# A change to a kernel

A Trainium2 kernel in raw Bass. Each change is traced through the code before it is run; then its result is given, and at the end why.

## The inputs

From the reference program:

~~~python
kernel_name = 'mk_hybrid_d1_jaxref_r4_1c4de5'
~~~

The reference program's inputs, by name, type and shape:

~~~text
L0_attn_a_x: float32 [1, 2048, 512]
L0_attn_a_w_project: float32 [1536, 512]
L0_attn_a_w_out: float32 [512, 512]
L0_attn_b_time_decay: float32 [512]
L0_attn_b_time_first: float32 [512]
L0_attn_b_time_mix_k: float32 [1, 1, 512]
L0_attn_b_time_mix_v: float32 [1, 1, 512]
L0_attn_b_time_mix_r: float32 [1, 1, 512]
L0_attn_b_key_w: float32 [512, 512]
L0_attn_b_value_w: float32 [512, 512]
L0_attn_b_receptance_w: float32 [512, 512]
L0_attn_b_output_w: float32 [512, 512]
L0_ffn_gate_w: float32 [512, 32]
L0_ffn_w_gate: float32 [32, 512, 352]
L0_ffn_w_up: float32 [32, 512, 352]
L0_ffn_w_down: float32 [32, 352, 512]
L0_ffn_sw_gate: float32 [512, 704]
L0_ffn_sw_up: float32 [512, 704]
L0_ffn_sw_down: float32 [704, 512]
~~~

## The kernel

This version passes the check below. Parts that the changes do not touch are left out, as marked.

~~~python
import math
from contextlib import ExitStack
import numpy as np
import concourse.bass as bass
from concourse import mybir
F32 = mybir.dt.float32
F32R = mybir.dt.float32r
BF16 = mybir.dt.bfloat16
I32 = mybir.dt.int32
U32 = mybir.dt.uint32
ALU = mybir.AluOpType
ACT = mybir.ActivationFunctionType
AX = mybir.AxisListType
P = 128
T = 2048
D = 512
KD = D // P
NT = T // P
# ... lines 19 to 26 left out
class Chain:
    def __init__(self, eng, sem):
        self.eng, self.sem, self.n = eng, sem, 0
    def step(self, instruction):
        instruction.then_inc(self.sem, 1)
        self.n += 1
    def wait(self):
        self.eng.wait_ge(self.sem, self.n)
    def link(self, instruction):
        self.step(instruction)
        self.wait()
class Kernel:
    def __init__(self, nc):
        self.nc, self.sems = nc, []
    def sem(self, name):
        self.sems.append(self.nc.alloc_semaphore(name=name))
        return self.sems[-1]
# ... lines 44 to 47 left out
    def dram(self, name, shape, dt=F32):
        return self.nc.dram_tensor(name, shape, dt, kind="Internal").ap()
# ... lines 50 to 63 left out
    def vector_stats(self, chain, b, x, tile_loaded=None):
# ... lines 65 to 93 left out
def stage_qkv(k, x, wqkv, ident, values, qk_hi, qk_lo):
    nc = k.nc
    with ExitStack() as s:
        def sb(name, shape, dt=F32):
            return s.enter_context(nc.sbuf_tensor(name, shape, dt))
# ... lines 99 to 130 left out
        with nc.Block() as block:
            @block.sync
            def _(sp):
                for t in range(BT):
                    sp.dma_start(x_in[:, t, :], x_rows[:, t, :]).then_inc(x_first[t], 16)
                for i in range(3):
                    sp.dma_start(raw(i), wqkv[:, :, part(i)]).then_inc(w_loaded, 16)
                    sp.wait_ge(w_loaded, 16 * (i + 1))
                for b in range(1, NB):
                    sp.dma_start(x_in[:, b * BT:(b + 1) * BT, :], x_rows[:, b * BT:(b + 1) * BT, :]).then_inc(x_in_sem[b], 16)
                for b in range(NB):
                    for c in range(NQK):
                        n = b * NQK + c
                        sp.wait_ge(hi_ready, n + 1)
                        sp.dma_start(qk_hi[c * P:(c + 1) * P, b * BW:(b + 1) * BW], hi[:, n % NS, :].bitcast(F32)).then_inc(stored[n % NS], 16)
                        sp.wait_ge(lo_ready, n + 1)
                        sp.dma_start(qk_lo[c * P:(c + 1) * P, b * BW:(b + 1) * BW], lo[:, n % NS, :].bitcast(F32)).then_inc(stored[n % NS], 16)
                for i in range(NS):
                    sp.wait_ge(stored[i], 32 * (NB * NQK // NS))
            @block.gpsimd
            def _(pool):
                make_identity(pool, ident, blank, ident_ready)
            @block.scalar
            def _(act):
# ... lines 155 to 185 left out
            def _(v):
# ... lines 187 to 198 left out
                def low_weights(i):
                    v.wait_ge(w_hi_ready, i + 1)
                    v.tensor_tensor(w_lo[:, :, part(i)], raw(i), w_hi[:, :, part(i)].bitcast(F32), ALU.subtract).then_inc(w_lo_ready, 1)
# ... lines 202 to 205 left out
                for b in range(NB):
# ... lines 207 to 211 left out
                    for i in range(PER):
                        if i < NQK:
# ... lines 214 to 217 left out
                            v.tensor_tensor(lo[:, q % NS, :], p_mm[:, (b * PER + i) % 4, :], hi[:, q % NS, :].bitcast(F32), ALU.subtract).then_inc(lo_ready, 1)
# ... lines 219 to 221 left out
            def _(pe):
# ... lines 223 to 259 left out
def stage_attention(k, ident, values, qk_hi, qk_lo, shift_rows, heads_out, x, resid, wo):
# ... lines 261 to 299 left out
    with ExitStack() as s:
        def sb(name, shape, dt=F32):
            return s.enter_context(nc.sbuf_tensor(name, shape, dt))
# ... lines 303 to 320 left out
        N_CONST, N_ROWS_CONST = 2, 2
# ... lines 322 to 363 left out
        def load_first(eng, stack, offset, j):
            at = slice(j * BW, (j + 1) * BW)
            for h in range(HPAIR):
                for part in range(3):
                    source = (qk_hi, qk_hi, qk_lo)[part] if offset == 0 else (qk_hi, qk_lo, qk_hi)[part]
                    eng.dma_start(stack[h][part * HD:(part + 1) * HD, at].bitcast(F32), source[offset + h * HD:offset + (h + 1) * HD, at]).then_inc(first_loaded[j], 16)
        with nc.Block() as block:
            @block.gpsimd
            def _(pool):
                chain = Chain(pool, blank)
                pool.memset(shift[:], 0.0).then_inc(rows_const, 1)
                chain.link(pool.memset(mask[:], 0.0))
                pool.affine_select(out=mask[:, BW - P:BW], in_=mask[:, BW - P:BW], compare_op=ALU.is_ge, fill=MASKED,
                                   base=0, pattern=[[-1, P]], channel_multiplier=1).then_inc(rows_const, 1)
                pool.wait_ge(rows_const, N_ROWS_CONST)
                for i in range(2):
                    for h in range(HPAIR):
                        chain.link(pool.memset(k_stack[i][h][NPART:P, :].bitcast(F32), 1.0))
                    chain.link(pool.memset(v_pair[i][:], 0.0))
                for i in range(2):
                    pool.memset(v_pair[i][:, :, :, HD:HD + 1], 1.0).then_inc(const, 1)
                def take_values(n, i):
                    own = values[:, :, bass.ds(n * HPAIR * HD, HPAIR * HD)]
                    pool.tensor_copy(v_pair[i][:, :, :, 0:HD], own.rearrange("p t (h d) -> p t h d", h=HPAIR)).then_inc(v_ready, 1)
                def pair(n, i, next_loads):
                    if is_first(n):
                        take_values(0, 0)
                    for m in DIAGONAL:
                        pool.wait_ge(probs_ready, n * NSTEP + m + 1)
                        pool.sem_inc(mask_order, 1)
                        pool.affine_select(out=probs[:, m % NPROB, :, 0:P], in_=probs[:, m % NPROB, :, 0:P], compare_op=ALU.is_ge, fill=0.0,
                                           base=0, pattern=[[0, HPAIR], [1, P]], channel_multiplier=-1).then_inc(masked, 1)
                        if m == last_step[0] and not is_last(n):
                            if not is_first(n):
                                pool.wait_ge(probs_free, n * NSTEP + NPROB)
                            take_values(n + 1, 1 - i)
                all_pairs(pool, pair)
            @block.sync
            def _(sp):
                def load_stacks(n, i):
                    for h in range(HPAIR):
                        for part, (q, kk) in enumerate(((qk_hi, qk_hi), (qk_hi, qk_lo), (qk_lo, qk_hi))):
                            dst = slice(part * HD, (part + 1) * HD)
                            sp.dma_start(q_stack[i][h][dst, :].bitcast(F32), q[bass.ds(n * HPAIR * HD + h * HD, HD), :]).then_inc(loaded[i], 16)
                            sp.dma_start(k_stack[i][h][dst, :].bitcast(F32), kk[bass.ds(n * HPAIR * HD + h * HD + D, HD), :]).then_inc(loaded[i], 16)
# ... lines 409 to 446 left out
            def _(act):
                for j in range(NB):
                    load_first(act, k_stack[0], D, j)
                act.wait_ge(const, N_CONST)
# ... lines 451 to 483 left out
            def _(v):
                v.wait_ge(rows_const, N_ROWS_CONST)
                def reduce_unit(n, m, h, ring):
# ... lines 487 to 494 left out
                    else:
                        v.tensor_reduce(part_max[:, h, t % BT, c:c + 1], p_ring[:, ring, 0:w], AX.X, ALU.max).then_inc(rows_free, 1)
                def block_shift(n, j):
                    g = n * NB + j
                    v.wait_ge(rows_free, n * NSTEP * HPAIR + (last_step[j] + 1) * HPAIR)
                    v.tensor_reduce(neg_max[:], part_max[:, :, :, 0:j + 1], AX.X, ALU.max, negate=True).then_inc(chain_max, 1)
# ... lines 501 to 505 left out
                    v.tensor_tensor(shift[:, 1, :], neg_max[:], shift[:, 0, :], ALU.subtract).then_inc(shift_ready, 1)
                def block_out(n, j, ring):
# ... lines 508 to 515 left out
                    v.tensor_tensor(own.rearrange("p t (h d) -> p t h d", h=HPAIR), turned_out[:, :, :, 0:HD],
                                    recip[:].to_broadcast([P, BT, HPAIR, HD]), ALU.mult).then_inc(turned_free, 1)
# ... lines 518 to 540 left out
            def _(pe):
# ... lines 542 to 574 left out
                def turn_shift(n, j, ring):
                    pe.wait_ge(shift_ready, n * NB + j + 1)
                    pe.transpose(p_ring[:, ring, 0:P], shift[:].rearrange("p a t -> p (a t)"), ident).then_inc(shift_turned, 1)
# ... lines 578 to 608 left out
                def pair(n, i, next_loads):
                    if is_first(n):
# ... lines 611 to 619 left out
                        pe.wait_ge(const, N_CONST)
# ... lines 621 to 653 left out
def stage_attn_out(k, w, ident, heads, resid):
    nc = k.nc
    with ExitStack() as s:
        def sb(name, shape, dt=F32):
            return s.enter_context(nc.sbuf_tensor(name, shape, dt))
# ... lines 659 to 667 left out
        with nc.Block() as block:
            @block.scalar
            def _(act):
                def high_heads(t):
                    act.wait_ge(turned, t + 1)
                    if t >= 2:
                        act.wait_ge(product, t - 1)
                    act.activation(heads_hi[:, t % 2, :, :], p_turn[:, t % 2, :, :], ACT.Copy).then_inc(hi_ready, 1)
                act.activation(w_hi[:], w, ACT.Copy).then_inc(w_hi_ready, 1)
                for t in range(NT):
                    high_heads(t)
            @block.vector
            def _(v):
                def low_heads(t):
                    v.wait_ge(hi_ready, t + 1)
                    v.tensor_tensor(heads_lo[:, t % 2, :, :], p_turn[:, t % 2, :, :], heads_hi[:, t % 2, :, :].bitcast(F32), ALU.subtract).then_inc(lo_ready, 1)
                def add_rows(t):
                    place = place_of(t // BT) + t % BT
                    v.wait_ge(product, t + 1)
                    v.tensor_tensor(resid[:, place, :], p_mm[:, t % 2, :], resid[:, place, :], ALU.add).then_inc(added, 1)
                v.wait_ge(w_hi_ready, 1)
                v.tensor_tensor(w_lo[:], w, w_hi[:].bitcast(F32), ALU.subtract).then_inc(w_lo_ready, 1)
                low_heads(0)
                for t in range(NT):
                    if t + 1 < NT:
                        low_heads(t + 1)
                    add_rows(t)
            @block.tensor
            def _(pe):
                def turn(t):
                    if t >= 2:
                        pe.wait_ge(lo_ready, t - 1)
                    for c in range(KD):
                        m = pe.transpose(p_turn[:, t % 2, c, :], heads[:, t, c * P:(c + 1) * P], ident)
                    m.then_inc(turned, 1)
                turn(0)
                pe.wait_ge(w_lo_ready, 1)
                for t in range(NT):
                    if t + 1 < NT:
                        turn(t + 1)
                    pe.wait_ge(lo_ready, t + 1)
                    if t >= 2:
                        pe.wait_ge(added, t - 1)
                    for c in range(KD):
                        pe.matmul(p_mm[:, t % 2, :], heads_hi[:, t % 2, c, :], w_hi[:, c, :], start=(c == 0), stop=False)
                        pe.matmul(p_mm[:, t % 2, :], heads_lo[:, t % 2, c, :], w_hi[:, c, :], start=False, stop=False)
                        m = pe.matmul(p_mm[:, t % 2, :], heads_hi[:, t % 2, c, :], w_lo[:, c, :], start=False, stop=(c == KD - 1))
                    m.then_inc(product, 1)
E = 32
# ... lines 717 to 727 left out
MAX_TILES = max(MIN_TILES * (E - m) + min(m * (T // P), (T * TOPK + (P - 1) * m) // P) for m in range(E + 1) if m * T >= T * TOPK - MIN_TILES * P * (E - m))
TILES = MAX_TILES
PER_TURN = 6
MAX_TURNS = -(-(MAX_TILES - 2) // PER_TURN)
AHEAD = 4
COLUMNS = 2 + MAX_TURNS * PER_TURN + AHEAD + 1
ROWS = T + P
# ... lines 735 to 740 left out
NROWS = 6
def place_of(b):
    return ORDER.index(b) * BT
class FirstExpert:
    def __init__(self, k, scope, name):
        nc = k.nc
        self.ids_in = scope.enter_context(nc.sbuf_tensor(f"{name}_ids_in", [P, NROWS], I32))
        self.ids_out = scope.enter_context(nc.sbuf_tensor(f"{name}_ids_out", [P, NROWS], I32))
        base = -(-nc.sbuf_base // 32) * 32
        self.bytes = 0
        def at(what, shape, dt, offset):
            size = 4 * math.prod(shape[1:])
            self.bytes = max(self.bytes, offset + size)
            return nc.alloc_sbuf_tensor_at(f"{name}_{what}", shape, dt, offset=base + offset), offset + size
        self.raw, end = at("raw", [P, RAW * WORDS], F32, 0)
        self.hi, end = at("hi", [P, SPLIT * WORDS], F32R, end)
        self.rows_in, end = at("rows_in", [P, NROWS, D + E], F32, self.after_up)
        self.lo, end = at("lo", [P, SPLIT * WORDS], F32R, end)
    after_up = 4 * (NT * D + 2 * BT * D + 768 + 2 * KD * (2 * FULL + 1) * P)
class Dispatch:
    def __init__(self, k, scope, name):
# ... lines 762 to 767 stand in the diff
        self.piece_expert = sb("piece_expert", [1, COLUMNS], I32)
        self.tile_expert = sb("tile_expert", [1, COLUMNS], I32)
        self.n_turns = sb("n_turns", [1, 1], I32)
        self.release = sb("release", [1, E], I32)
def stage_router(k, name, ident, resid, source, gate_w, shared_up, shared_down, xn_rows, acc_rows, disp, first, weights):
# ... lines 773 to 776 left out
    with ExitStack() as s:
        def sb(what, shape, dt=F32):
            return s.enter_context(nc.sbuf_tensor(f"{name}_{what}", shape, dt))
# ... lines 780 to 782 left out
        total = sb("total", [P, E])
        tiles_f = sb("tiles_f", [P, E])
# ... lines 785 to 800 left out
        taken_b = sb("taken_b", [P, NT * E], BF16)
        iota_p = sb("iota_p", [P, P])
        iota_t = sb("iota_t", [P, TILES])
        column = sb("column", [P, 2, 2])
        token1 = sb("token1", [P, NT])
# ... lines 806 to 810 left out
        end = sb("end", [P, E])
        place = masked
        picked = taken
        slot_f = sb("slot_f", [P, TOPK, NT])
        slot_i = sb("slot_i", [P, TOPK, NT], I32)
        tile_i = sb("tile_i", [P, TOPK, NT], I32)
        tile_of = sb("tile_of", [P, TOPK, NT])
        row_of = sb("row_of", [P, TOPK, NT])
        NR = 8
        row_hot = sb("row_hot", [P, NR, P], F32R)
# ... lines 821 to 826 stand in the diff
        quotient_i = sb("quotient_i", [P, 4], I32)
        quotient = sb("quotient", [P, 4])
        piece_of = sb("piece_of", [P, 4])
# ... lines 830 to 833 left out
        acc = sb("acc", [P, 2, D])
# ... lines 835 to 837 left out
        p_count = s.enter_context(nc.psum_tensor(f"{name}_p_count", [P, NT, E], F32))
        p_table = s.enter_context(nc.psum_tensor(f"{name}_p_table", [P, TILES], F32))
        with ExitStack() as early:
            def sb_early(what, shape, dt=F32):
                return early.enter_context(nc.sbuf_tensor(f"{name}_{what}", shape, dt))
# ... lines 843 to 847 left out
        xT_lo = sb("xT_lo", [P, KD, BW], F32R)
        gate = sb("gate", [P, 2, BW])
        h = sb("h", [P, 2, BW])
# ... lines 851 to 856 stand in the diff
            return k.sem(f"{name}_{what}")
        gate_loaded, down_loaded = sem("gate_loaded"), sem("down_loaded")
        up_loaded = [sem(f"up_loaded{i}") for i in range(2)]
        up_hi_ready, up_lo_ready, down_hi_ready, down_lo_ready = sem("up_hi_ready"), sem("up_lo_ready"), sem("down_hi_ready"), sem("down_lo_ready")
        consts, pool_steps, steps = sem("consts"), sem("pool_steps"), sem("vector_steps")
# ... lines 862 to 864 left out
        resid_loaded = [sem(f"resid_loaded{b}") for b in range(NB)]
        top_ready, exp_ready, weights_ready, weights_stored = sem("top_ready"), sem("exp_ready"), sem("weights_ready"), sem("weights_stored")
        taken_ready, before_ready, before_read, total_ready = sem("taken_ready"), sem("before_ready"), sem("before_read"), sem("total_ready")
# ... lines 868 to 873 stand in the diff
        first_gathered = sem("first_gathered")
        FIRST = [slice(0, PIECE), slice(PIECE, WORDS)]
        xn_stored, xn_reloaded, spare_stored = [sem(f"xn_stored{i}") for i in range(2)], [sem(f"xn_reloaded{i}") for i in range(2)], sem("spare_stored")
        hots = [(kk, t) for kk in range(TOPK) for t in range(NT)]
        hots_at, n = {}, 0
        for i in range(1, NB):
            for g in range(NG):
                if (i, g) >= (1, 4) and n < len(hots):
                    hots_at[i, g] = (n, min(n + 4, len(hots)))
# ... lines 883 to 889 stand in the diff
            def _(sp):
                if source is not None:
                    resid_in = rows(source)
# ... lines 893 to 898 left out
                for i in range(2):
                    sp.dma_start(wup[i][:], shared_up[:, :, UP_HALF[i]]).then_inc(up_loaded[i], 16)
                xn_out, acc_out = rows(xn_rows[0:T, 0:D]), rows(acc_rows[0:T, :])
# ... lines 902 to 908 stand in the diff
                    if b == 1:
                        sp.wait_ge(up_lo_ready, 1)
                        sp.dma_start(wdown[:, 0:FULL, :], shared_down[0:FULL * P, :].rearrange("(c p) d -> p c d", p=P)).then_inc(down_loaded, 16)
# ... lines 912 to 918 left out
                sp.dma_start(rows(xn_rows[0:T, D:D + E]), weight[:]).then_inc(weights_stored, 16)
                for n in range(NT):
                    t = ORDER[n // BT] * BT + n % BT
                    sp.wait_ge(acc_ready, n + 1)
                    sp.dma_start(acc_out[:, t, :], acc[:, n % 2, :]).then_inc(acc_stored[n % 2], 16)
                    if n == 3 * BT - 1:
                        sp.dma_start(first.raw[:, 0:WORDS], weights[0:1, :, :].rearrange("e p w -> (e p) w")).then_inc(first_loaded, 16)
# ... lines 926 to 932 stand in the diff
                chain = Chain(pool, pool_steps)
                pool.memset(acc[:, 0, :], 0.0).then_inc(consts, 1)
# ... lines 935 to 940 stand in the diff
                pool.iota(iota_e[:], [[1, E]], base=0, channel_multiplier=0, allow_small_or_imprecise_dtypes=True).then_inc(consts, 1)
                pool.iota(iota_p[:], [[1, P]], base=0, channel_multiplier=0, allow_small_or_imprecise_dtypes=True).then_inc(consts, 1)
                pool.iota(iota_t[:], [[1, TILES]], base=0, channel_multiplier=0, allow_small_or_imprecise_dtypes=True).then_inc(consts, 1)
                pool.iota(column[:], [[1, 2], [P, 2]], base=0, channel_multiplier=1, allow_small_or_imprecise_dtypes=True).then_inc(consts, 1)
                pool.iota(spare1[:], [[1, 1]], base=T + 1, channel_multiplier=1, allow_small_or_imprecise_dtypes=True).then_inc(consts, 1)
                pool.iota(token1[:], [[P, NT]], base=1, channel_multiplier=1, allow_small_or_imprecise_dtypes=True).then_inc(consts, 1)
                pool.affine_select(out=before_b[:], in_=zeros_b[:], compare_op=ALU.is_ge, fill=1.0, base=0,
                                   pattern=[[-1, P]], channel_multiplier=1).then_inc(consts, 1)
                for i in range(NB):
                    for f in range(NF):
# ... lines 951 to 955 left out
                            pool.sem_inc(lo_order, 1)
                        rest = hidden_lo[:, f, :] if f < FULL else hidden_hi[TAIL:P, FULL, :]
# ... lines 958 to 964 stand in the diff
                    pool.indirect_dma_start(out=first.rows_in[:, t, :], out_offset=None, in_=xn_rows,
                                            in_offset=bass.IndirectOffsetOnAxis(ap=first.ids_in[:, t:t + 1].bitcast(U32), axis=0)).then_inc(first_gathered, 16)
                pool.wait_ge(first_gathered, 16 * AHEAD)
            @block.scalar
            def _(act):
# ... lines 970 to 1017 left out
                for i in range(NB):
# ... lines 1019 to 1024 left out
                    for f in range(NF):
# ... lines 1026 to 1028 left out
                        if i == NB - 1 and f in (3, 4):
                            act.wait_ge(first_loaded, 16)
                            act.wait_ge(group_done, i * PER + KD)
                            act.activation(first.hi[:, FIRST[f - 3]], first.raw[:, FIRST[f - 3]], ACT.Copy).then_inc(first_hi_ready, 1)
# ... lines 1033 to 1037 left out
            def _(v):
                chain = Chain(v, steps)
                def low_rows(i):
                    for c in range(KD):
                        v.wait_ge(xT_hi_ready, i * KD + c + 1)
                        v.tensor_tensor(xT_lo[:, c, :], p_mm[:, (i * PER + c) % 4, :], xT_hi[:, c, :].bitcast(F32), ALU.subtract).then_inc(xT_lo_ready, 1)
# ... lines 1044 to 1050 left out
                        v.tensor_tensor(h[:, m % 2, :], gate[:, m % 2, :], p_mm[:, (q + 1) % 4, :], ALU.mult).then_inc(h_ready, 1)
                    else:
                        v.tensor_tensor(h[0:TAIL, m % 2, :], gate[TAIL:P, m % 2, :], p_mm[TAIL:P, q % 4, :], ALU.mult).then_inc(h_ready, 1)
# ... lines 1054 to 1060 stand in the diff
                def tile_hots(i, g):
                    for n in range(*hots_at.get((i, g), (0, 0))):
                        kk, t = hots[n]
                        if n >= NR:
                            v.wait_ge(hot_used, n - NR + 1)
                        v.tensor_scalar(tile_hot[:, n % NR, :], iota_t[:], tile_of[:, kk, t:t + 1], token1[:, t:t + 1], ALU.is_equal, ALU.mult).then_inc(tile_hot_ready, 1)
                        v.tensor_scalar(row_hot[:, n % NR, :], iota_p[:], row_of[:, kk, t:t + 1], None, ALU.is_equal).then_inc(row_hot_ready, 1)
                def statistics(first, last, roots):
                    span = slice(first, last)
# ... lines 1070 to 1095 left out
                for i in range(2):
                    v.wait_ge(up_hi_ready, i + 1)
                    v.tensor_tensor(wup_lo[:, :, UP_HALF[i]], wup[i][:], wup_hi[:, :, UP_HALF[i]].bitcast(F32), ALU.subtract).then_inc(up_lo_ready, 1)
                low_rows(0)
                v.wait_ge(down_hi_ready, 1)
                v.tensor_tensor(wdown_lo[:], wdown[:, 0:NF, :], wdown_hi[:].bitcast(F32), ALU.subtract).then_inc(down_lo_ready, 1)
                v.wait_ge(consts, N_CONST)
# ... lines 1103 to 1136 left out
                v.tensor_copy(taken_b[:], taken[:].rearrange("p t e -> p (t e)")).then_inc(taken_ready, 1)
# ... lines 1138 to 1144 left out
                v.tensor_tensor(weight[:], weight[:], weight_sum[:].unsqueeze(2).to_broadcast([P, NT, E]), ALU.mult).then_inc(weights_ready, 1)
# ... lines 1146 to 1148 left out
                v.tensor_copy(place[:], p_count[:]).then_inc(before_read, 1)
# ... lines 1150 to 1176 left out
                v.scalar_tensor_tensor(row_of[:], tile_of[:], -float(P), slot_f[:], ALU.mult, ALU.add).then_inc(slots_ready, 1)
# ... lines 1178 to 1199 left out
                v.tensor_scalar(of_column[:, 3, :], expert_of[:, 2:4], float(E - 1), None, ALU.min).then_inc(columns_ready, 1)
                chain.wait()
                v.sem_inc(columns_ready, 1)
                def read_columns(first, outs):
                    v.wait_ge(column_row_ready, first + 1)
                    for n, out in enumerate(outs):
                        v.tensor_copy(out[:], column_row[:, n * 2 * P:n * 2 * P + COLUMNS]).then_inc(column_row_read, 1)
                for i in range(1, NB):
# ... lines 1208 to 1211 left out
                    for f in range(NF):
# ... lines 1213 to 1225 left out
                        if (i, f) == (1, 5):
# ... lines 1227 to 1229 left out
                            chain.link(v.tensor_scalar(disp.n_turns[:], disp.n_turns[:], 10, None, ALU.arith_shift_right))
                            chain.step(v.memset(disp.release[:, 0:SPLIT], MIN_TILES))
                            chain.link(v.tensor_scalar(disp.release[:, SPLIT:E], end[0:1, 0:E - SPLIT], float(MIN_TILES), None, ALU.add))
                        if (i, f) == (last_hots[0], last_hots[1] // 2 + 1):
                            v.wait_ge(hot_used, len(hots))
                            chain.link(v.tensor_copy(table[:, 0, :], p_table[:]))
                            chain.link(v.tensor_scalar(table[:, 1, :], table[:, 0, :], 0.0, spare1[:], ALU.is_equal, ALU.mult))
                            chain.link(v.tensor_tensor(table[:, 1, :], table[:, 1, :], table[:, 0, :], ALU.add))
                            chain.step(v.tensor_scalar(disp.row_ids[:, TILES:], spare1[:].to_broadcast([P, COLUMNS - TILES]), -1.0, None, ALU.add))
# ... lines 1239 to 1251 stand in the diff
            def _(pe):
                def turn_early(b):
                    pe.wait_ge(normed, (b + 1) * BT)
                    for c in range(KD):
                        if b >= 1:
                            pe.wait_ge(xTf_ready, (b - 1) * KD + c + 1)
                        for t in range(BT):
                            m = pe.transpose(turn_banks[c][:, t * P:(t + 1) * P], xn[:, b % 2 * BT + t, c * P:(c + 1) * P], ident)
# ... lines 1260 to 1284 left out
                def turn(i):
# ... lines 1286 to 1288 left out
                    for c in range(KD):
                        q = i * PER + c
                        wait_bank(q)
                        for t in range(BT):
                            m = pe.transpose(p_mm[:, q % 4, t * P:(t + 1) * P], xn[:, slot * BT + t, c * P:(c + 1) * P], ident)
                        m.then_inc(group_done, 1)
                def up(i):
                    pe.wait_ge(xT_lo_ready, (i + 1) * KD)
                    for g in range(NG):
                        q = i * PER + KD + g
                        wait_bank(q)
                        parts = [(c, ws, xs) for c in range(KD) for ws, xs in ((wup_hi, xT_hi), (wup_hi, xT_lo), (wup_lo, xT_hi))]
                        for n, (c, ws, xs) in enumerate(parts):
# ... lines 1302 to 1307 stand in the diff
                            pe.wait_ge(column_row_read, 2)
                            column_rows(1)
                        if (i, g) == (1, 10):
                            pe.wait_ge(column_row_read, 4)
                            column_rows(2)
                def down(i):
                    def chunks(t, first, last):
                        n = i * BT + t
                        if first == 0 and n >= 2:
# ... lines 1317 to 1358 left out
                pe.matmul(count, before_b[:], taken_b[:], start=True, stop=True).then_inc(before_ready, 1)
                turn(1)
                pe.wait_ge(before_read, 1)
                pe.matmul(count, ones_b[:], taken_b[:], start=True, stop=True).then_inc(total_ready, 1)
# ... lines 1363 to 1372 left out
def stage_experts(k, name, ident, weights, xn_rows, acc_rows, disp, first):
    nc = k.nc
    with ExitStack() as s:
        def sb(what, shape, dt=F32):
            return s.enter_context(nc.sbuf_tensor(f"{name}_{what}", shape, dt))
        NY = 3
        raw, hi, lo, rows_in, ids_in, ids_out = first.raw, first.hi, first.lo, first.rows_in, first.ids_in, first.ids_out
        sb("first", [P, first.bytes // 4])
# ... lines 1381 to 1392 left out
        def sem(what):
            return k.sem(f"{name}_{what}")
        consts, loaded = sem("consts"), sem("loaded")
# ... lines 1396 to 1401 left out
        ids_in_ready, ids_out_ready, ids_out_free = sem("ids_in_ready"), sem("ids_out_ready"), sem("ids_out_free")
# ... lines 1403 to 1413 left out
        with nc.Block() as block:
            @block.sync
            def _(sp):
                sp.sem_inc(loaded, LOADS * 16)
                for n in range(LOADS):
                    sp.dma_start(raw[:, WORDS + n * PART:WORDS + (n + 1) * PART], weights[1:2, :, n * PART:(n + 1) * PART].rearrange("e p w -> (e p) w")).then_inc(loaded, 16)
                sp.wait_ge(loaded, 2 * LOADS * 16)
                with sp.Fori(RAW, E) as e:
                    sp.wait_ge(split_done, number(sp, disp.release[0:1, bass.ds(e, 1)], TILES + MIN_TILES))
                    sp.sem_inc(raw_free, 1)
                    expert, at = weights[bass.ds(e, 1), :, :].rearrange("e p w -> (e p) w"), (e % RAW) * WORDS
                    for n in range(LOADS):
                        sp.dma_start(raw[:, bass.ds(at + n * PART, PART)], expert[:, n * PART:(n + 1) * PART]).then_inc(loaded, 16)
                        sp.wait_ge(loaded, e * (LOADS * 16) + (n + 1) * 16)
                        sp.sem_inc(raw_free, 1)
            @block.gpsimd
            def _(pool):
                def gather(t, i):
                    pool.wait_ge(ids_in_ready, t + 1)
                    pool.sem_inc(gather_order, 1)
                    pool.indirect_dma_start(out=rows_in[:, i, :], out_offset=None, in_=xn_rows,
                                            in_offset=bass.IndirectOffsetOnAxis(ap=ids_in[:, i:i + 1].bitcast(U32), axis=0)).then_inc(gathered[i], 16)
                def add(t, i, n):
                    pool.wait_ge(ids_out_ready, t + 1)
# ... lines 1438 to 1446 left out
                pool.memset(hidden[:], 0.0).then_inc(consts, 1)
# ... lines 1448 to 1466 left out
            def _(act):
# ... lines 1468 to 1476 left out
                def split_next(t, expert, source, place):
# ... lines 1478 to 1484 left out
                    act.activation(hi[:, bass.ds(place, PIECE)], raw[:, bass.ds(source, PIECE)], ACT.Copy).then_inc(split_hi_ready, 1)
# ... lines 1486 to 1522 left out
            def _(v):
                def rest_of_rows(t, i):
                    v.wait_ge(rows_hi_ready, t + 1)
                    v.tensor_tensor(rows_lo[:, i, :, :], p_turn[:], rows_hi[:, i, :, :].bitcast(F32), ALU.subtract).then_inc(rows_lo_ready, 1)
# ... lines 1527 to 1530 left out
                def next_piece(t):
                    return at_tile(v, disp.piece_from, t, RAW * WORDS - PIECE), at_tile(v, disp.piece_to, t, SPLIT * WORDS - PIECE)
                def rest_of_piece(t, source, place):
                    v.wait_ge(split_hi_ready, FIRST_PIECES + t + 1)
                    v.tensor_tensor(lo[:, bass.ds(place, PIECE)], raw[:, bass.ds(source, PIECE)], hi[:, bass.ds(place, PIECE)].bitcast(F32),
                                    ALU.subtract).then_inc(split_done, 1)
                def rest_of_hidden(t, i):
                    v.wait_ge(hidden_hi_ready, t + 1)
                    v.tensor_tensor(hidden_lo[:, i, :, :], p_hid[:], hidden_hi[:, i, :, :].bitcast(F32), ALU.subtract).then_inc(hidden_lo_ready, 1)
                def next_ids(t, i, o):
# ... lines 1541 to 1547 stand in the diff
                v.sem_inc(split_done, 2)
                v.wait_ge(consts, 1)
                rest_of_rows(0, 0)
# ... lines 1551 to 1555 left out
                v.tensor_tensor(lo[:, WORDS + PIECE:2 * WORDS], raw[:, WORDS + PIECE:2 * WORDS], hi[:, WORDS + PIECE:2 * WORDS].bitcast(F32),
                                ALU.subtract).then_inc(split_done, 1)
# ... lines 1558 to 1574 left out
            def _(pe):
# ... lines 1576 to 1636 left out
def stage_rwkv(k, ident, x_rows, mixes, decay, first, w_kvr, w_out, out_rows):
# ... lines 1638 to 1642 left out
    with ExitStack() as s:
        def sb(what, shape, dt=F32):
            return s.enter_context(nc.sbuf_tensor(f"r_{what}", shape, dt))
# ... lines 1646 to 1673 left out
        def sem(what):
            return k.sem(f"r_{what}")
# ... lines 1676 to 1686 left out
        out_stored = [sem(f"out_stored{t}") for t in range(BT)]
        x_tiles, out_tiles = rows(x_rows), rows(out_rows)
        with nc.Block() as block:
            @block.sync
            def _(sp):
                for t in range(BT):
                    sp.dma_start(xn[:, 0, t, :], x_tiles[:, t, :]).then_inc(x_first[t], 16)
                sp.dma_start(mix[:], mixes).then_inc(vec_loaded, 16)
                sp.dma_start(w[:], decay).then_inc(vec_loaded, 16)
                sp.dma_start(u[:], first).then_inc(vec_loaded, 16)
                for j in range(3):
                    sp.dma_start(wkvr[:, j, :, :], w_kvr[:, j, :, :]).then_inc(w_loaded[j], 16)
                sp.dma_start(xn[:, 1, :, :], x_tiles[:, BT:2 * BT, :]).then_inc(x_loaded[1], 16)
                sp.dma_start(wo[:], w_out).then_inc(wo_loaded, 16)
                for t in range(BT):
                    sp.dma_start(x_add[:, t, :], x_tiles[:, t, :]).then_inc(x_add_loaded[t], 16)
                for b in range(2, NB):
                    sp.wait_ge(turned, (b - 1) * BT)
                    sp.dma_start(xn[:, b % 2, :, :], x_tiles[:, b * BT:(b + 1) * BT, :]).then_inc(x_loaded[b % 2], 16)
                for b in range(NB):
                    for t in range(BT):
                        sp.wait_ge(out_added, b * BT + t + 1)
                        sp.dma_start(out_tiles[:, b * BT + t, :], x_add[:, t, :]).then_inc(out_stored[t], 16)
                    for t in range(BT):
                        sp.wait_ge(out_stored[t], 16 * (b + 1))
                        if b + 1 < NB:
                            sp.dma_start(x_add[:, t, :], x_tiles[:, (b + 1) * BT + t, :]).then_inc(x_add_loaded[t], 16)
            @block.gpsimd
            def _(pool):
                chain = Chain(pool, pool_steps)
                def fraction_top(n):
                    c = n % KD
                    pool.wait_ge(e_ready, n + 1)
                    chain.step(pool.tensor_tensor(vv[:, n % NV, :], e[:, n % NV, 1, :], vv[:, n % NV, :], ALU.mult))
                    pool.wait_ge(scans_done, 2 * (n + 1))
                    if n >= 2:
                        pool.wait_ge(y_ready, n - 1)
                    chain.step(pool.tensor_tensor(top[:, n % 2, :], e[:, n % NV, 0, :], state[:, AA_, c, 0:BW], ALU.mult))
                    chain.wait()
                    pool.tensor_tensor(top[:, n % 2, :], top[:, n % 2, :], vv[:, n % NV, :], ALU.add).then_inc(top_ready, 1)
                for n in range(UNITS):
                    if n >= 1:
                        fraction_top(n - 1)
                    pool.wait_ge(kt_ready, n + 1)
                    pool.wait_ge(copied, 3 * n + V_ + 1)
                    if n >= 2:
                        pool.wait_ge(scans_done, 2 * (n - 1))
                    chain.link(pool.tensor_tensor(ev[:, n % 2, :], kt[:, n % 2, 1, :], vv[:, n % NV, :], ALU.mult))
                    pool.sem_inc(ev_ready, 1)
                fraction_top(UNITS - 1)
            @block.scalar
            def _(act):
# ... lines 1739 to 1817 left out
            def _(v):
# ... lines 1819 to 1836 left out
                def advance_peak(n):
# ... lines 1838 to 1842 left out
                    v.tensor_tensor(delta[:, n % 2, :], kk[:, n % 2, :], state[:, PP_, c, 0:BW], ALU.subtract).then_inc(delta_ready, 1)
# ... lines 1844 to 1918 left out
            def _(pe):
# ... lines 1920 to 1983 left out
def lay_rwkv(inputs):
# ... lines 1985 to 1987 left out
    return {
# ... lines 1989 to 1992 left out
        "wout": on_partitions(a["output_w"].T),
    }
OPERANDS = ["x", "w_project", "w_attn_out", "gate_w", "shared_up", "shared_down", "expert_weights",
            "mixes", "decay", "first", "w_kvr", "w_rwkv_out"]
def build(nc, x, w_project, w_attn_out, gate_w, shared_up, shared_down, expert_weights,
          mixes, decay, first, w_kvr, w_rwkv_out, out):
    x2, out2 = x.rearrange("b t d -> (b t) d"), out.rearrange("b t d -> (b t) d")
    with ExitStack() as ctx:
        k = Kernel(nc)
# ... lines 2002 to 2009 stand in the diff
                with ExitStack() as r:
                    resid = r.enter_context(nc.sbuf_tensor(f"resid{n}", [P, NT, D], F32))
                    if fill is not None:
                        fill(resid)
                    stage_router(k, f"f{n}", ident, resid, source, gate_w, shared_up, shared_down, xn_rows, acc_rows, disp, first, expert_weights)
# ... lines 2015 to 2021 stand in the diff
                stage_qkv(k, x2, w_project, ident, values, qk_hi, qk_lo)
                k.end_stage()
                heads = s.enter_context(nc.sbuf_tensor("heads", [P, NT, D], F32))
                stage_attention(k, ident, values, qk_hi, qk_lo, shift_rows, heads, x2, resid, w_attn_out)
# ... lines 2026 to 2042 stand in the diff
    ffn, rwkv = lay_ffn(inputs), lay_rwkv(inputs)
    x = np.ascontiguousarray(np.asarray(inputs["L0_attn_a_x"]))
    laid_out = {
        "x": x,
        "w_project": on_partitions(np.asarray(inputs["L0_attn_a_w_project"]).T),
        "w_attn_out": on_partitions(np.asarray(inputs["L0_attn_a_w_out"]).T),
        "gate_w": ffn["gate_w"], "shared_up": ffn["sup"], "shared_down": ffn["sdown"],
        "expert_weights": ffn["experts"],
        "mixes": rwkv["mixes"], "decay": rwkv["decay"], "first": rwkv["first"],
# ... lines 2052 to 2062 left out
~~~

## The check

Each version is built for the chip and then run in the instruction-level simulator with its race detector on. The run must end, and the outputs must be finite and agree with the reference within bounds. A version can fail by a data race, a semaphore race, a deadlock, NaN or inf, wrong values, a read of memory that it has not written, or a refusal by the build. The simulator fills memory that was never written with NaN and refuses most reads of bytes that still belong to an earlier tile.

## Change 1, to the kernel above

~~~diff
--- before.py
+++ after.py
@@ -762,6 +762,7 @@
         def sb(what, shape, dt):
             return scope.enter_context(k.nc.sbuf_tensor(f"{name}_{what}", shape, dt))
         self.row_ids = sb("row_ids", [P, COLUMNS], I32)
+        self.token_ids = sb("token_ids", [P, COLUMNS], I32)
         self.weights_at = sb("weights_at", [1, COLUMNS], I32)
         self.piece_from = sb("piece_from", [1, COLUMNS], I32)
         self.piece_to = sb("piece_to", [1, COLUMNS], I32)
@@ -821,6 +822,12 @@
         tile_hot = sb("tile_hot", [P, NR, TILES], F32R)
         table = sb("table", [P, 2, TILES])
         spare1 = sb("spare1", [P, 1])
+        ones_f = sb("ones_f", [P, P])
+        absent1 = sb("absent1", [P, E])
+        diagonal = sb("diagonal", [P, 2, E])
+        tile_span = sb("tile_span", [P, 2])
+        absent_e = sb("absent_e", [P, 1])
+        span_hot = sb("span_hot", [P, TILES])
         ended = sb("ended", [P, 4, E])
         expert_of = sb("expert_of", [P, 4])
         begin_of = sb("begin_of", [P, 4])
@@ -851,6 +858,7 @@
         hidden_hi = sb("hidden_hi", [P, NF, BW], F32R)
         hidden_lo = sb("hidden_lo", [P, FULL, BW], F32R)
         turn_banks = [p_down[:], p_count[:].rearrange("p t e -> p (t e)"), p_mm[:, 0, :], p_mm[:, 1, :]]
+        count_bank = p_count[:].rearrange("p t e -> p (t e)")
         down_banks = [p_down[:], p_logits[:].rearrange("p t e -> p (t e)")]
         column_row = p_count[0:1].rearrange("p t e -> p (t e)")
         def sem(what):
@@ -868,6 +876,7 @@
         columns_ready, column_row_ready, column_row_read = sem("columns_ready"), sem("column_row_ready"), sem("column_row_read")
         slots_ready, row_hot_ready, tile_hot_ready, hot_used = sem("slots_ready"), sem("row_hot_ready"), sem("tile_hot_ready"), sem("hot_used")
         gate_ready, h_ready, hidden_hi_ready, hidden_lo_ready = sem("gate_ready"), sem("h_ready"), sem("hidden_hi_ready"), sem("hidden_lo_ready")
+        absent_ready, absent_turned, span_hot_ready, fill_done = sem("absent_ready"), sem("absent_turned"), sem("span_hot_ready"), sem("fill_done")
         down_done, acc_ready, lo_order = sem("down_done"), sem("acc_ready"), sem("lo_order")
         acc_stored = [sem(f"acc_stored{i}") for i in range(2)]
         first_loaded, first_hi_ready, first_lo_ready, first_ids_ready = sem("first_loaded"), sem("first_hi_ready"), sem("first_lo_ready"), sem("first_ids_ready")
@@ -883,7 +892,7 @@
                     n += 4
         assert n >= len(hots)
         last_hots = max(hots_at)
-        N_CONST = 13
+        N_CONST = 14
         UP_HALF = [slice(0, NF * P), slice(NF * P, NG * P)]
         with nc.Block() as block:
             @block.sync
@@ -902,7 +911,6 @@
                 sp.wait_ge(consts, N_CONST)
                 sp.dma_start(xn_rows[T:ROWS, 0:D], acc[:, 0, :]).then_inc(spare_stored, 16)
                 sp.dma_start(xn_rows[T:ROWS, D:D + E], acc[:, 0, 0:E]).then_inc(spare_stored, 16)
-                sp.dma_start(acc_rows[T:ROWS, :], acc[:, 0, :]).then_inc(spare_stored, 16)
                 for b in range(NB):
                     sp.wait_ge(normed, (b + 1) * BT)
                     sp.dma_start(xn_out[:, b * BT:(b + 1) * BT, :], xn[:, b % 2 * BT:(b % 2 + 1) * BT, :]).then_inc(xn_stored[b % 2], 16)
@@ -926,7 +934,7 @@
                 for i in range(2):
                     sp.wait_ge(acc_stored[i], 16 * NT // 2)
                     sp.wait_ge(xn_reloaded[i], 16)
-                sp.wait_ge(spare_stored, 48)
+                sp.wait_ge(spare_stored, 32)
                 sp.wait_ge(weights_stored, 16)
             @block.gpsimd
             def _(pool):
@@ -935,6 +943,7 @@
                 chain.link(pool.memset(zeros_b[:], 0.0))
                 pool.memset(ones_b[:], 1.0).then_inc(consts, 1)
                 pool.memset(ones_e[:], 1.0).then_inc(consts, 1)
+                pool.memset(ones_f[:], 1.0).then_inc(consts, 1)
                 pool.memset(beaten[:], 0.0).then_inc(consts, 1)
                 pool.memset(rank[:], 0.0).then_inc(consts, 1)
                 pool.memset(of_column[:], 0.0).then_inc(consts, 1)
@@ -958,7 +967,7 @@
                         pool.tensor_tensor(rest, h[0:z, m % 2, :], hidden_hi[0:z, f, :].bitcast(F32), ALU.subtract).then_inc(hidden_lo_ready, 1)
                 for i in range(2):
                     pool.wait_ge(xn_stored[i], 16 * 2)
-                pool.wait_ge(spare_stored, 48)
+                pool.wait_ge(spare_stored, 32)
                 pool.wait_ge(weights_stored, 16)
                 for t in range(AHEAD):
                     pool.wait_ge(first_ids_ready, t + 1)
@@ -1054,7 +1063,7 @@
                 def add_rows(n):
                     v.wait_ge(down_done, n + 1)
                     if n < 2:
-                        v.wait_ge(spare_stored, 48)
+                        v.wait_ge(spare_stored, 32)
                     else:
                         v.wait_ge(acc_stored[n % 2], 16 * (n // 2))
                     v.tensor_tensor(acc[:, n % 2, :], down_banks[n % 2], resid[:, n, :], ALU.add).then_inc(acc_ready, 1)
@@ -1239,13 +1248,32 @@
                             chain.link(v.tensor_scalar(disp.row_ids[:, 0:TILES], table[:, 1, :], -1.0, None, ALU.add))
                             for t in range(NROWS):
                                 v.tensor_copy(first.ids_in[:, t:t + 1], disp.row_ids[:, t:t + 1]).then_inc(first_ids_ready, 1)
-                            for t in range(2):
-                                v.tensor_copy(first.ids_out[:, t:t + 1], disp.row_ids[:, t:t + 1]).then_inc(first_ids_ready, 1)
+                        if (i, f) == (2, 2):
+                            chain.link(v.tensor_scalar(place[:].rearrange("p t e -> p (t e)"), taken_b[:], -1.0, 1.0, ALU.mult, ALU.add))
+                            chain.link(v.tensor_tensor(place[:], place[:], token1[:].unsqueeze(2).to_broadcast([P, NT, E]), ALU.mult))
+                            v.tensor_reduce(absent1[:], place[:].rearrange("p t e -> p e t"), AX.X, ALU.max).then_inc(absent_ready, 1)
+                            chain.step(v.tensor_tensor(diagonal[0:E, 0, :], tiles_f[0:E, :], ident[0:E, 0:E], ALU.mult))
+                            chain.link(v.tensor_tensor(diagonal[0:E, 1, :], end[0:E, :], ident[0:E, 0:E], ALU.mult))
+                            chain.link(v.tensor_reduce(tile_span[0:E, :], diagonal[0:E], AX.X, ALU.add))
+                            chain.link(v.tensor_tensor(tile_span[0:E, 0:1], tile_span[0:E, 1:2], tile_span[0:E, 0:1], ALU.subtract))
+                        if (i, f) == (2, 5):
+                            v.wait_ge(absent_turned, 1)
+                            chain.link(v.tensor_reduce(absent_e[0:E, :], count_bank[0:E, 0:P], AX.X, ALU.max))
+                            chain.link(v.tensor_scalar(absent_e[0:E, :], absent_e[0:E, :], 1.0, None, ALU.max))
+                            chain.link(v.tensor_scalar(span_hot[0:E, :], iota_t[0:E, :], tile_span[0:E, 1:2], absent_e[0:E, :], ALU.is_lt, ALU.mult))
+                            v.scalar_tensor_tensor(span_hot[0:E, :], iota_t[0:E, :], tile_span[0:E, 0:1], span_hot[0:E, :], ALU.is_ge, ALU.mult).then_inc(span_hot_ready, 1)
                         if i == NB - 1 and f >= NF - 2:
                             n = f - (NF - 2)
                             v.wait_ge(weights_stored, 16)
                             v.wait_ge(first_hi_ready, n + 1)
                             v.tensor_tensor(first.lo[:, FIRST[n]], first.raw[:, FIRST[n]], first.hi[:, FIRST[n]].bitcast(F32), ALU.subtract).then_inc(first_lo_ready, 1)
+                v.wait_ge(fill_done, 1)
+                chain.link(v.scalar_tensor_tensor(table[:, 1, :], table[:, 0, :], 0.0, count_bank[:, 0:TILES], ALU.is_equal, ALU.mult))
+                chain.link(v.tensor_tensor(table[:, 1, :], table[:, 1, :], table[:, 0, :], ALU.add))
+                chain.step(v.memset(disp.token_ids[:, TILES:], 0))
+                chain.link(v.tensor_scalar(disp.token_ids[:, 0:TILES], table[:, 1, :], -1.0, 0.0, ALU.add, ALU.max))
+                for t in range(2):
+                    v.tensor_copy(first.ids_out[:, t:t + 1], disp.token_ids[:, t:t + 1]).then_inc(first_ids_ready, 1)
                 for t in range(BT):
                     add_rows((NB - 1) * BT + t)
             @block.tensor
@@ -1302,6 +1330,13 @@
                             m = pe.matmul(p_mm[:, q % 4, :], ws[:, c, g * P:(g + 1) * P], xs[:, c, :], start=(n == 0), stop=(n == len(parts) - 1))
                         m.then_inc(group_done, 1)
                         tables(i, g)
+                        if (i, g) == (2, 6):
+                            pe.wait_ge(absent_ready, 1)
+                            pe.wait_ge(column_row_read, 5)
+                            pe.transpose(count_bank[0:E, 0:P], absent1[:], ident).then_inc(absent_turned, 1)
+                        if (i, g) == (3, 2):
+                            pe.wait_ge(span_hot_ready, 1)
+                            pe.matmul(count_bank[:, 0:TILES], ones_f[0:E, :], span_hot[0:E, :], start=True, stop=True).then_inc(fill_done, 1)
                         if (i, g) == (1, 6):
                             column_rows(0)
                         if (i, g) == (1, 8):
@@ -1541,7 +1576,7 @@
                     v.tensor_copy(ids_in[:, i:i + 1], disp.row_ids[:, bass.ds(t + AHEAD, 1)]).then_inc(ids_in_ready, 1)
                     v.wait_ge(y_free, t)
                     v.sem_inc(ids_out_free, 1)
-                    v.tensor_copy(ids_out[:, o:o + 1], disp.row_ids[:, bass.ds(t, 1)]).then_inc(ids_out_ready, 1)
+                    v.tensor_copy(ids_out[:, o:o + 1], disp.token_ids[:, bass.ds(t, 1)]).then_inc(ids_out_ready, 1)
                 n_turns = turns(v)
                 v.sem_inc(ids_in_ready, NROWS)
                 v.sem_inc(ids_out_ready, 2)
@@ -2002,8 +2037,8 @@
         qk_hi, qk_lo = k.dram("qk_hi", [2 * D, T]), k.dram("qk_lo", [2 * D, T])
         shift_rows = k.dram("shift_rows", [2, 2 * BW])
         ident = ctx.enter_context(nc.sbuf_tensor("ident", [P, P], F32))[:]
-        def layer(n, fill, source):
-            xn_rows, acc_rows = k.dram(f"xn_rows{n}", [ROWS, D + E]), k.dram(f"acc_rows{n}", [ROWS, D])
+        def layer(n, fill, source, acc_rows):
+            xn_rows = k.dram(f"xn_rows{n}", [ROWS, D + E])
             with ExitStack() as s:
                 disp = Dispatch(k, s, f"disp{n}")
                 first = FirstExpert(k, s, f"first{n}")
@@ -2015,7 +2050,6 @@
                     k.end_stage()
                 stage_experts(k, f"g{n}", ident, expert_weights, xn_rows, acc_rows, disp, first)
                 k.end_stage()
-            return acc_rows[0:T, :]
         def attention(resid):
             with ExitStack() as s:
                 values = s.enter_context(nc.sbuf_tensor("values", [P, NT, D], F32))
@@ -2026,17 +2060,12 @@
                 k.end_stage()
                 stage_attn_out(k, values[:, 0:KD, :], ident, heads, resid)
                 k.end_stage()
-        first_rows = layer(1, attention, None)
+        mixed_rows = k.dram("mixed_rows", [T, D])
+        layer(1, attention, None, mixed_rows)
         time_mixed = k.dram("time_mixed", [T, D])
-        stage_rwkv(k, ident, first_rows, mixes, decay, first, w_kvr, w_rwkv_out, time_mixed)
+        stage_rwkv(k, ident, mixed_rows, mixes, decay, first, w_kvr, w_rwkv_out, time_mixed)
         k.end_stage()
-        second_rows = layer(2, None, time_mixed)
-        out_stored = k.sem("out_stored")
-        with nc.Block() as block:
-            @block.sync
-            def _(sp):
-                sp.dma_start(out2, second_rows).then_inc(out_stored, 16)
-                sp.wait_ge(out_stored, 16)
+        layer(2, None, time_mixed, out2)
 def kernel(**inputs):
     import concourse.bacc as bacc
     from concourse.bass_utils import run_bass_kernel_spmd
~~~

### Trace

1. The hunks in order.
   - Dispatch gains `token_ids` [P, COLUMNS] I32.
   - The router gains `ones_f`, `absent1`, `diagonal`, `tile_span`, `absent_e`, `span_hot`, the view `count_bank` of `p_count`, and the semaphores `absent_ready`, `absent_turned`, `span_hot_ready`, `fill_done`.
   - `N_CONST` goes from 13 to 14, with a memset of `ones_f`.
   - The store to `acc_rows[T:ROWS]` goes, and three `spare_stored` waits go from 48 to 32.
   - The vector fills of `first.ids_out` move to the tail and read `token_ids`. New vector blocks stand at (2,2), (2,5) and the tail.
   - The tensor engine gets a transpose at (2,6) and a matmul at (3,2), both into `count_bank`.
   - The expert stage takes `ids_out` from `token_ids`.
   - `layer` receives `acc_rows` as `mixed_rows` [T, D] or `out2`; the final copy block goes.

2. Constants. The printed increments of `consts` are acc, ones_b, ones_e, beaten, rank, of_column, iota_e, iota_p, iota_t, column, spare1, token1, before_b: 13. With `ones_f` there are 14, equal to `N_CONST`. The tensor engine reads `ones_f` after `span_hot_ready`, whose producer, the vector queue, has passed `v.wait_ge(consts, N_CONST)`. That orders the write.

3. Spare stores. Two DMAs of 16 remain, so 32 is the full count. Sync's final wait, Pool's wait before the gathers and `add_rows` for n < 2 all use 32. No printed use of 48 remains.

4. Can a scatter still reach rows T and up of the smaller target? `row_ids` may hold T + p for padding and is still used for gathers from `xn_rows`, which keeps ROWS rows. The scatter index is `table[:, 1] - 1`, clamped below at 0. Real entries are token 0..2047, fills are an absent token or 0, and columns past TILES are memset to 0. The index stays within T.

5. The fill value. `place` becomes (1 - taken) * token1. The max over t gives the largest absent token (plus 1) of each expert per partition. The transpose turns [P, E] to [E, P], and the second max makes one value per expert, raised to at least 1. `tile_span` is (end - tiles, end): the diagonal product keeps only expert p on partition p. `end` is inclusive, as `disp.release` uses it. `span_hot` is iota < end times absent, then iota >= begin times that. The ones matmul over E partitions sums disjoint spans, giving one integer at most 2048 per tile on all partitions.

6. Does a padding row spoil its target token? Padding gathers a spare row whose data and weight columns are zeros from `acc[:, 0, :]`, so its addend is zero. Several padding rows now name one token in one DMA. The Trainium skill's DMA page says a repeated index in an accumulating scatter keeps the initial value plus one addend; here that addend is zero. The token is absent from the expert, so no real row of the tile names it. An expert that takes all 2048 tokens fills 16 tiles exactly and needs no fill unless extra tiles exist, in which case every row is padding.

7. Do scatters of different tiles collide newly? Tiles of different experts already share tokens through top-k, and formerly shared the spare rows, so ordering between adds was needed before. The body of `add` is left out. The final target's ordinary rows are stored and waited through `acc_stored` before the router ends.

8. `p_count` ownership. The last earlier users are the column rows, read by `read_columns` with one `column_row_read` increment per output. Outputs fit two per 512-column row, and five dispatch rows (weights_at, piece_from, piece_to, piece_expert, tile_expert) make 2, 4, 5. So `wait_ge(column_row_read, 5)` covers the last read. The matmul at (3,2) overwrites the bank after `span_hot_ready`; the vector's read of the bank for `absent_e` was completed by `chain.link` before that. The tail reads after `fill_done`. No bank conflict appears.

9. Deadlock at (2,6) and (2,5)? The tensor engine finishes group 6, runs `tables`, then waits `absent_ready`. The vector at f = 2 needs only groups 4 and 5, so it produces that. The vector at f = 5 waits `absent_turned`; the transpose follows group 6, whose bank needs group 2 released, from f = 1. The third column read must come before the vector takes group 7, at f = 3 of i = 2; its line is left out, but the rows are produced at (1,10), near vector (1,5). At (3,2) the tensor engine needs vector (2,5), which depends on nothing later than (2,6) and the group for f = 5. No cycle is shown.

10. Operands and same-engine hazards. `scalar_tensor_tensor` in the tail has one PSUM input. Pointer scalars are fp32 [E, 1]. All partitions start at 0. `diagonal` is stepped then linked, and the wait counts both. `tile_span`, `absent_e` and `span_hot` are linked before the next read; the last `span_hot` write carries the semaphore. `absent1` is read only after `absent_ready`. The matmul has both operands F32, as the transposes do.

11. Is the memory of `table` still its own at the tail? `first.rows_in` and `first.lo` lie over router buffers by fixed offset: rows_in at `after_up` for 6 * 544 * 4 = 13056 bytes, lo after it. The new tail reads `table[:, 0, :]` after `first.lo` has been partly written and while gathers into rows_in may run. Formerly `table` was dead by then. The buffers from `total` and `tiles_f`, through left-out lines, to `slot_f` and then `row_hot` (8 * 128 * 4 = 4096 bytes) and `tile_hot` precede `table`. The wait on `weights_stored` before writing lo suggests lo covers some of those earlier buffers. `acc` lies after `table` and stays live in the passing code, so lo's first WORDS stop before it. WORDS is not printed, so the overlap cannot be shown.

12. The other buffers that the new lines use under the overlay: `place`, `tiles_f`, `end` are used at (2,2), before Pool's i = 3 loop ends; `span_hot` and `ones_f` are read at (3,2), before the vector's f = 4 lo writes, which follow later groups. New buffers come after `tile_hot`, so buffers before them do not shift against `first`.

13. Space grows by roughly 512 + 128 + 256 + two [P, 1 or 2] pads + 4 * TILES + 4 * COLUMNS, about 2 KiB; the total cannot be formed.

14. Forecast: the counts, the bank handover and the indices close. The riskiest new access is the tail read of `table[:, 0, :]` beside `first.lo`; `acc`, standing live behind it, bounds the overlap without excluding it. The `p_count` reuse is closed by `pe.wait_ge(column_row_read, 5)`. A pass is the likelier result, with a wrong value or race through the overlay as the remaining risk.

Verdict before the run: it passes the check (chance of passing: 69 in 100).

### Result

The version failed with a data race.

~~~text
RaceCondition: Single-core race (core 0)
READ(f1_table) without proper synchronization with prior op WRITE(first1_lo_52) which is DVE instruction #1685, but this READ is only synchronized with DVE instructions through #1675.
Prior Instruction I-8351 : DVE TensorTensor wait:S[f1_first_hi_ready]>=2 out=[dt.float32r@first1_lo_52_set+2176:[[13056, 128], [1, 2176]]] in=[dt.float32@first1_raw_49_set+2176:[[8704, 128], [1, 2176]], dt.float32@first1_hi_50_set+2176:[[13056, 128], [1, 2176]]] op=AluOpType.subtract  update:S[f1_first_lo_ready]++1
Current Instruction I-8353 : DVE TensorScalarPtr wait:S[f1_fill_done]>=1 out=[dt.float32@f1_table_set+152:[[304, 128], [1, 152]]] in=[dt.float32@f1_table_set:[[304, 128], [1, 152]], 0, dt.float32@f1_p_count_set:[[512, 128], [1, 152]]] op0=AluOpType.is_equal reverse0=False op1=AluOpType.mult reverse1=False apply_transpose=False is_tensor_scalar_addr=False is_scalar_tensor_tensor=True is_tensor_tensor_scan=False negate_second_output=False  update:S[f1_vector_steps]++1
~~~

## Trying a fix

Step 11 names the fault. `READ(f1_table)`, I-8353, follows I-8351's write of `first1_lo_52` from word 2176, over the same bytes. A semaphore would order a read of overwritten data; the whole final use of `table` must precede the `first.lo` write that covers it, and `f == NF - 3` puts it before both.

~~~diff
--- before.py
+++ after.py
@@ -1263,4 +1263,12 @@
                             chain.link(v.tensor_scalar(span_hot[0:E, :], iota_t[0:E, :], tile_span[0:E, 1:2], absent_e[0:E, :], ALU.is_lt, ALU.mult))
                             v.scalar_tensor_tensor(span_hot[0:E, :], iota_t[0:E, :], tile_span[0:E, 0:1], span_hot[0:E, :], ALU.is_ge, ALU.mult).then_inc(span_hot_ready, 1)
+                        if (i, f) == (NB - 1, NF - 3):
+                            v.wait_ge(fill_done, 1)
+                            chain.link(v.scalar_tensor_tensor(table[:, 1, :], table[:, 0, :], 0.0, count_bank[:, 0:TILES], ALU.is_equal, ALU.mult))
+                            chain.link(v.tensor_tensor(table[:, 1, :], table[:, 1, :], table[:, 0, :], ALU.add))
+                            chain.step(v.memset(disp.token_ids[:, TILES:], 0))
+                            chain.link(v.tensor_scalar(disp.token_ids[:, 0:TILES], table[:, 1, :], -1.0, 0.0, ALU.add, ALU.max))
+                            for t in range(2):
+                                v.tensor_copy(first.ids_out[:, t:t + 1], disp.token_ids[:, t:t + 1]).then_inc(first_ids_ready, 1)
                         if i == NB - 1 and f >= NF - 2:
                             n = f - (NF - 2)
@@ -1268,11 +1276,4 @@
                             v.wait_ge(first_hi_ready, n + 1)
                             v.tensor_tensor(first.lo[:, FIRST[n]], first.raw[:, FIRST[n]], first.hi[:, FIRST[n]].bitcast(F32), ALU.subtract).then_inc(first_lo_ready, 1)
-                v.wait_ge(fill_done, 1)
-                chain.link(v.scalar_tensor_tensor(table[:, 1, :], table[:, 0, :], 0.0, count_bank[:, 0:TILES], ALU.is_equal, ALU.mult))
-                chain.link(v.tensor_tensor(table[:, 1, :], table[:, 1, :], table[:, 0, :], ALU.add))
-                chain.step(v.memset(disp.token_ids[:, TILES:], 0))
-                chain.link(v.tensor_scalar(disp.token_ids[:, 0:TILES], table[:, 1, :], -1.0, 0.0, ALU.add, ALU.max))
-                for t in range(2):
-                    v.tensor_copy(first.ids_out[:, t:t + 1], disp.token_ids[:, t:t + 1]).then_inc(first_ids_ready, 1)
                 for t in range(BT):
                     add_rows((NB - 1) * BT + t)
~~~

Every access to `table` now completes through the chain before the first write of `first.lo`. The matmul that raises `fill_done` follows group (3, 2), before the groups that vector f = 3 likely consumes, so the wait adds no cycle. The block stands after the table build in the loop text, even if both fall on (3, 3). Semaphore totals and space stay the same. The remaining risk is a fault in the later expert scatters or values that the race hid. Chance of passing: 82 in 100.

The patched version stopped with an error in the simulator.

~~~text
ValueError: indirect scatter repeats destination indices within one instruction (index: positions) {2047: [101, 102, 103, 104, 105, 106, 107, 108, 109, 110, 111, 112, 113, 114, 115, 116, 117, 118, 119, 120, 121, 122, 123, 124, 125, 126, 127]} with compute_op=add: trn2 combines the initial value with ONE of those positions' data, not all of them; destination indices must be unique within an indirect DMA
~~~

### A second try, on top of the first

The race is gone; a refusal it hid now shows: the accumulating scatter names 2047 at positions 101 to 127. The maximum into `absent_e` leaves one token per expert, which the ones matmul gives to every padding row. Clamped and memset columns repeat token 0 likewise. Step 6 saw repeats but accepted them. A repair needs distinct tokens within a tile. `absent1` already holds them: token t * 128 + p differs with partition p. Its transpose as `lhsT`, with spans as 0 or 1, gives each row its own absent token. Where no span or absent token exists, token p serves: `token1[:, 0:1]`, or `spare1` minus T + 1 past TILES. An expert holding all 16 tokens of one partition remains a limit.

~~~diff
--- before.py
+++ after.py
@@ -823,9 +823,8 @@
         table = sb("table", [P, 2, TILES])
         spare1 = sb("spare1", [P, 1])
-        ones_f = sb("ones_f", [P, P])
+        absent_t = sb("absent_t", [P, P])
         absent1 = sb("absent1", [P, E])
         diagonal = sb("diagonal", [P, 2, E])
         tile_span = sb("tile_span", [P, 2])
-        absent_e = sb("absent_e", [P, 1])
         span_hot = sb("span_hot", [P, TILES])
         ended = sb("ended", [P, 4, E])
@@ -893,5 +892,5 @@
         assert n >= len(hots)
         last_hots = max(hots_at)
-        N_CONST = 14
+        N_CONST = 13
         UP_HALF = [slice(0, NF * P), slice(NF * P, NG * P)]
         with nc.Block() as block:
@@ -944,5 +943,4 @@
                 pool.memset(ones_b[:], 1.0).then_inc(consts, 1)
                 pool.memset(ones_e[:], 1.0).then_inc(consts, 1)
-                pool.memset(ones_f[:], 1.0).then_inc(consts, 1)
                 pool.memset(beaten[:], 0.0).then_inc(consts, 1)
                 pool.memset(rank[:], 0.0).then_inc(consts, 1)
@@ -1259,13 +1257,13 @@
                         if (i, f) == (2, 5):
                             v.wait_ge(absent_turned, 1)
-                            chain.link(v.tensor_reduce(absent_e[0:E, :], count_bank[0:E, 0:P], AX.X, ALU.max))
-                            chain.link(v.tensor_scalar(absent_e[0:E, :], absent_e[0:E, :], 1.0, None, ALU.max))
-                            chain.link(v.tensor_scalar(span_hot[0:E, :], iota_t[0:E, :], tile_span[0:E, 1:2], absent_e[0:E, :], ALU.is_lt, ALU.mult))
+                            chain.link(v.tensor_copy(absent_t[0:E, :], count_bank[0:E, 0:P]))
+                            chain.link(v.tensor_scalar(span_hot[0:E, :], iota_t[0:E, :], tile_span[0:E, 1:2], None, ALU.is_lt))
                             v.scalar_tensor_tensor(span_hot[0:E, :], iota_t[0:E, :], tile_span[0:E, 0:1], span_hot[0:E, :], ALU.is_ge, ALU.mult).then_inc(span_hot_ready, 1)
                         if (i, f) == (NB - 1, NF - 3):
                             v.wait_ge(fill_done, 1)
-                            chain.link(v.scalar_tensor_tensor(table[:, 1, :], table[:, 0, :], 0.0, count_bank[:, 0:TILES], ALU.is_equal, ALU.mult))
+                            chain.link(v.tensor_scalar(table[:, 1, :], count_bank[:, 0:TILES], token1[:, 0:1], None, ALU.max))
+                            chain.link(v.scalar_tensor_tensor(table[:, 1, :], table[:, 0, :], 0.0, table[:, 1, :], ALU.is_equal, ALU.mult))
                             chain.link(v.tensor_tensor(table[:, 1, :], table[:, 1, :], table[:, 0, :], ALU.add))
-                            chain.step(v.memset(disp.token_ids[:, TILES:], 0))
+                            chain.step(v.tensor_scalar(disp.token_ids[:, TILES:], spare1[:].to_broadcast([P, COLUMNS - TILES]), -float(T + 1), None, ALU.add))
                             chain.link(v.tensor_scalar(disp.token_ids[:, 0:TILES], table[:, 1, :], -1.0, 0.0, ALU.add, ALU.max))
                             for t in range(2):
@@ -1338,5 +1336,5 @@
                         if (i, g) == (3, 2):
                             pe.wait_ge(span_hot_ready, 1)
-                            pe.matmul(count_bank[:, 0:TILES], ones_f[0:E, :], span_hot[0:E, :], start=True, stop=True).then_inc(fill_done, 1)
+                            pe.matmul(count_bank[:, 0:TILES], absent_t[0:E, :], span_hot[0:E, :], start=True, stop=True).then_inc(fill_done, 1)
                         if (i, g) == (1, 6):
                             column_rows(0)
~~~

Padding rows of one tile now differ by partition and name tokens absent from the expert, so neither each other nor a real row is repeated; empty columns name tokens 0 to 127 once. `N_CONST` matches its 13 increments again, and the copy is linked before the matmul reuses the bank. The main risks are a heavily loaded expert with no absent token on some partition, and an ordering fault among scatters in left-out `add` lines. Chance of passing: 77 in 100.

The patched version passed the check.

The run confirms both cures under the simulator; the patched version was not run on a chip. The race and the repeated index are gone, with no more order than the early use of `table` needs. The second try's sentence that neither each other's nor a real row's token is repeated rests on the expert leaving a token absent on each padding row's partition. Its limit was not met in this run: where an expert holds all 16 tokens of a partition, `token1[:, 0:1]` can still name a real row of the same tile. If the padding row's zero is then the one addend that lands, the real row's addend is lost. The single absent token of change 1 did not have that case, so this fallback is the place left to mend. The spans rest on left-out lines that compute `tiles_f` and `end`, and the order among the scatters rests on the left-out lines of `add`. No hunk was tested alone.

## Why change 1 failed

Two rules decide the case. The first is about lifetime: a buffer under an overlay has to be read for the last time before the overlay is written over its bytes. The Trainium skill's Vector engine page adds that same-engine order does not make a dependent read safe. Before the change, `table` was dead once `row_ids` was built, so the `first.lo` writes found nothing live there. A chip would be harmed too: the tail reads a `table` already overwritten and takes wrong scatter ids from it, and a semaphore alone would not help (not run).

The second rule, from the skill's DMA page, is that destination indices are unique within one indirect DMA, whatever the addends. The kernel before the change had this for padding: `spare1` differs by partition, so the padding rows of a tile named different spare rows, and no real token lies there. Change 1 replaced them with one token per expert. A zero addend is an argument about the sum, and the check refuses the repeat before it comes to values. By the same rule a chip keeps the initial value plus one addend, here zero, so the refusal shows a broken rule and not a wrong sum.

The trace in hindsight. Step 11 found the place and then talked itself out of it. It held that `acc` "stays live in the passing code, so lo's first WORDS stop before it", and that "the overlap cannot be shown". A bound at `acc` says nothing about `table`, which is allocated before `acc` and lies inside that bound. `WORDS` was not printed, but the first message gives it: a slice of 2176 words at 2176 makes `PIECE` 2176 and `WORDS` 4352. What the printed code did show is that the change extended the life of `table` past writes into an overlay that step 11 itself placed over router buffers. That gap alone should have pulled the chance well below 69.

Step 10 checked the chaining of the new vector lines, but did not set the tail's reads of `table` against the `first.lo` writes just ahead of them.

Step 6 quoted the rule on repeated indices and excused the repeats by their zero addends, and step 4 tested only the range of the index. Step 14 then counted the indices as closed. The partition-wise tokens of an expert in `absent1` were already unique wherever they were not zero; the second maximum, which step 5 traced, threw that away.

To carry over. When a change reads an old buffer later than before, and another tensor is laid over that region by offset, check every overlay write between the old last use and the new read; a live buffer further on does not clear the ones before it. When it redirects padding rows of a scatter, check that the new indices are unique within one DMA as well as in range.
